# A change to a kernel

A Trainium2 kernel in raw Bass. Each change is traced through the code before it is run; then its result is given, and at the end why.

## The inputs

From the reference program:

~~~python
kernel_name = 'mk_gnn_ffn_d2_gnn_r16_70a71f'
~~~

The reference program's inputs, by name, type and shape:

~~~text
x: float32 [6250, 256]
src: int32 [100000]
dst: int32 [100000]
edge_attr_64: float32 [100000, 64]
L0_gnn_u: float32 [64, 128]
L0_gnn_W1: float32 [448, 512]
L0_gnn_b1: float32 [512]
L0_gnn_W2: float32 [512, 256]
L0_gnn_b2: float32 [256]
L0_ffn_Wr: float32 [256, 8]
L0_ffn_br: float32 [8]
L0_ffn_W1: float32 [8, 256, 512]
L0_ffn_b1: float32 [8, 512]
L0_ffn_W2: float32 [8, 512, 256]
L0_ffn_b2: float32 [8, 256]
L0_ffn_gamma: float32 [256]
L0_ffn_beta: float32 [256]
L1_gnn_W: float32 [256, 256]
L1_ffn_gate_w: float32 [256, 8]
L1_ffn_gate_b: float32 [8]
L1_ffn_w1: float32 [8, 256, 1024]
L1_ffn_b1: float32 [8, 1024]
L1_ffn_w2: float32 [8, 1024, 256]
L1_ffn_b2: float32 [8, 256]
~~~

## The kernel

This version passes the check below. Parts that the changes do not touch are left out, as marked.

~~~python
import concourse.bass as bass
from concourse import mybir
from contextlib import ExitStack
NODES, EDGES, D, DE, DG = 6250, 100000, 256, 64, 128
P = 125
T, ET = NODES // P, EDGES // P
GT = 2
G, N = T // GT, GT * P
EB = 10
B = ET // EB
K = 5
HID0, HID1, HID2 = 512, 512, 1024
E, CAP = 8, 977
# ... lines 14 to 42 left out
assert GA * NK >= KD
FARM = 131072.0
WN = 96
# ... lines 46 to 51 stand in the diff
NV = 4
NS = 4
FAR = 65536.0
# ... lines 55 to 68 left out
class Steps:
    def __init__(self, sem=None):
        self.sem, self.base, self.k = sem, 0, 0
    def up(self):
        self.k += 1
        return 1
    def value(self):
        return self.base + self.k
def in_turns(eng, steps, body, total, head, tail, unit, first=0):
    per = 0
    for g in range(first, first + head):
        had = steps.value()
        body(g)
        per = steps.value() - had
    start = steps.value()
    with eng.Fori((first + head) // unit, (total - tail) // unit) as i:
        for s in range(unit):
            g = i * unit + s
            steps.base, steps.k = start + (g - first - head) * per, 0
            body(g, s)
            assert steps.k == per
    steps.base, steps.k = start + (total - tail - first - head) * per, 0
    for g in range(total - tail, total):
        body(g)
# ... lines 93 to 99 left out
def build(nc, a, out):
# ... lines 101 to 103 left out
    with ctx:
        def sb(name, shape, dt=f32):
            return ctx.enter_context(nc.sbuf_tensor(name, shape, dt))
        def sem(name):
            return ctx.enter_context(nc.semaphore(name))
# ... lines 109 to 131 left out
        xh = sb("xh", [P, 2, GT, D])
        xTg = area("xTg", [128, 2, 2, N])
        yb = sb("yb", [P, 2, GT, D])
        wk_area = sb("wk", [P, 2 * GT * D])
        wk = wk_area[:, :].rearrange("p (s t d) -> p s t d", s=2, t=GT)
        ends = area("ends", [128, 2 * 8 * N])
        KEPT = 3 * ET
# ... lines 139 to 143 left out
        ident = sb("ident", [128, 128])
        before = sb("before", [P, P])
        ones_all = sb("ones", [128, P])
# ... lines 147 to 161 left out
        stat = sb("stat", [P, 2, GT, 6])
# ... lines 163 to 169 left out
        stat5 = sb("stat5", [P, 5, 6])
        mv5 = sb("mv5", [P, 5, 2])
        mv1 = sb("mv1", [P, T, 2])
# ... lines 173 to 176 left out
        dis = sb("dis", [P, T])
# ... lines 178 to 193 left out
        gw = sb("gw", [128, 2, E])
# ... lines 195 to 197 left out
        ps = ctx.enter_context(nc.psum_tensor("ps", [128, 8, 512], f32))
# ... lines 199 to 202 left out
        S, o = cut(big, P, o, 2 * EB * P)
# ... lines 204 to 206 left out
        S = S.rearrange("p (s t q) -> p s t q", s=2, t=EB)
# ... lines 208 to 271 left out
        h0_whole = ends[:, 0:2 * 8 * N].rearrange("p (s m n) -> p s m n", s=2, m=8)
        h0_lo = over("h0_lo", "ends", 0, [128, 2, 8, N])
# ... lines 274 to 276 left out
        h_row = wk_area[:, GT * D:2 * GT * D].rearrange("p (t d) -> p t d", t=GT)
# ... lines 278 to 281 left out
        accT = big[:, 0:2 * NB].rearrange("p (c n) -> p c n", c=2)
# ... lines 283 to 294 left out
        hT_flat = hT[:, :, :, :].rearrange("p s m n -> p (s m n)")
        h_in_r = over("h_in_r", "hT", 0, [128, 3, 2, D])
        dst_sel, o = cut(hT_flat, BR, 3 * 2 * D, 2 * 720)
        dst_sel = dst_sel.bitcast(bf16).rearrange("p (s q) -> p s q", s=2)
        kept_dst, o = cut(hT_flat, BR, o, KS)
        at_words, o = cut(hT_flat, 1, o, NHB)
        at_words = at_words.bitcast(i32)
        range_words, o = cut(hT_flat, 1, o, len(RANGES) + 1)
        range_words = range_words.bitcast(i32)
        assert o <= 4000
        kept_lo = xTg[:, :, :, :].rearrange("p a c n -> p (a c n)")[:, 0:KS]
        idx4 = idx_a[:, :, :].rearrange("p s (j k) -> p (s j) k", j=2)
        tab_in = ends[:, 2800:2800 + 2 * ND * TB + ND]
# ... lines 308 to 314 left out
        slot_token, slot_none, slot_from, slot_to = (wk_area[0:P, k * E * ST:(k + 1) * E * ST] for k in range(4))
        slot_from, slot_to = slot_from.bitcast(u32), slot_to.bitcast(u32)
        gate = big[0:P, 8240:8240 + 10 * T * E].rearrange("p (k q) -> p k q", k=10)
# ... lines 318 to 323 stand in the diff
        XE = -(-2 * ST * XW // 8) * 8
        assert XE + 2 * HID2 + 8 * D <= 8240
# ... lines 326 to 335 left out
        xT_hi = over("xT_hi", "xTg", 0, [128, 2, 2, N])
# ... lines 337 to 348 left out
        s_dve, s_pool = sem("dve_steps"), sem("pool_steps")
# ... lines 350 to 378 left out
        s_onto, s_offs, s_gk, s_pair, s_acc = sem("window_select_set"), sem("window_offsets_set"), [sem(f"half_block_gathered{i}") for i in range(4)], sem("window_sums_in_psum"), sem("window_sums_added")
        s_idx = sem("step_indices_set")
# ... lines 381 to 387 stand in the diff
        s_xe, s_wE = [sem(f"slot_rows_in{i}") for i in range(2)], [sem(f"wE_in{i}") for i in range(2)]
        s_t5, s_t5hi, s_t5lo = sem("slots_T_in_psum"), sem("slots_T_hi"), sem("slots_T_lo")
# ... lines 390 to 398 left out
        s_accT, ACCT = s_cmm, G
        s_upd, UPD = s_h0, 4 * G
        s_hplo, HPLO = s_h1, 2 * G
        s_endk, ENDK = s_raw, 32
        s_tabs, TABS = s_t1, G
# ... lines 404 to 418 left out
        def _(sp):
            steps = Steps()
# ... lines 421 to 432 left out
            def load_hidden(g, s=None):
                s = g % 2 if s is None else s
# ... lines 435 to 466 left out
            sp.dma_start(ends_kept, ends[0:P, 0:KEPT]).then_inc(s_kept, 16)
# ... lines 468 to 484 left out
            def store_h(g, s=None):
                if isinstance(g, int) and g == G - 2:
                    sp.wait_ge(s_oB, G)
                    sp.dma_start(ends[0:P, 0:KEPT], ends_kept).then_inc(s_back, 16)
# ... lines 489 to 532 left out
            def store_x3(g, s=None):
                s = g % 2 if s is None else s
                n = bass.ds(g * GT, GT)
                sp.wait_ge(s_upd, UPD + g + 1)
# ... lines 537 to 546 left out
            sp.wait_ge(s_upd, UPD + 1)
# ... lines 548 to 566 left out
        def _(act):
# ... lines 568 to 572 left out
            def low_column(b):
# ... lines 574 to 581 left out
                act.activation(to_row[k], pos[:, n], ACT.Copy).then_inc(s_col, 1)
# ... lines 583 to 597 left out
            act.dma_start(gw[:, :, :], a["L1_ffn_gate_w"].rearrange("(c p) e -> p c e", p=128)).then_inc(s_cst, 16)
# ... lines 599 to 611 left out
            def T0_copy(g, s):
                act.wait_ge(s_t0, g + 1)
                act.activation(xTg[:, s], ps[:, s, 0:2 * N].rearrange("p (c n) -> p c n", c=2), ACT.Copy).then_inc(s_t0e, 1)
# ... lines 615 to 640 left out
            def place_kept(c, part):
# ... lines 642 to 645 left out
                with act.Fori(*KEEP_PARTS[part]) as h:
                    first = act.value_load(first_words[0:1, bass.ds(c * TB + h, 1)], min_val=0, max_val=KD - CAPS[c])
                    first = nc.s_assert_within(first, 0, KD - CAPS[c], skip_runtime_bounds_check_because="a bucket starts at a tile of its chunk")
                    act.activation(to[:, :, bass.ds(h, 1), o_:o_ + CAPS[c]].rearrange("p c a k -> p c (a k)"), keep[:, :, bass.ds(first, CAPS[c])], ACT.Copy).then_inc(s_kset, 1)
# ... lines 650 to 661 left out
            def aT_copy(g, s):
                act.wait_ge(s_aT, g + 1)
                act.activation(aT[:, s], ps[0:DE, 6, s * N:(s + 1) * N], ACT.Copy).then_inc(s_aTe, 1)
# ... lines 665 to 697 left out
            def x_hi(g, s):
                if not (isinstance(g, int) and g < 2):
                    act.wait_ge(s_hB, g * 4 - 4)
                act.activation(xB_hi[:, s], xnT[:, :, bass.ds(g * N, N)], ACT.Copy).then_inc(s_xhi, 1)
            def T2_copy(g, s):
                act.wait_ge(s_t2, g + 1)
                act.activation(xTg[:, s], ps[:, 0, 0:2 * N].rearrange("p (c n) -> p c n", c=2), ACT.Copy).then_inc(s_t2e, 1)
# ... lines 705 to 713 left out
            def hidden0(g, s):
                def hi(i):
                    act.wait_ge(s_hBe, g * 4 + (i + 1))
                    act.activation(h_hi[:, s, 2 * i:2 * i + 2, :], h0_whole[:, s, 2 * i:2 * i + 2, :], ACT.Copy).then_inc(s_hBhi, 1)
# ... lines 718 to 727 left out
            def ln1_again(g, s):
                if not (isinstance(g, int) and g < 2):
                    act.wait_ge(s_yr, YR + g - 1)
                for t in range(GT):
                    n = bass.ds(g * GT + t, 1)
                    i_ = act.activation(yb[:, s, t, :], x[:, n, :].rearrange("p a d -> p (a d)"), ACT.Identity, bias=ln1_bias[:, n], scale=rstd1[:, n])
                i_.then_inc(s_z, 1)
            def ffn0(g, s=None):
                fixed = isinstance(g, int)
                s = g % 2 if s is None else s
# ... lines 738 to 751 left out
            for k in range(2):
                h = slice(k * HID1, (k + 1) * HID1)
                act.activation(wB1_hi[:, :, h], wB1[:, :, h], ACT.Copy).then_inc(s_wBhi, 1)
            x_hi(0, 0)
            for k in range(2):
                h = slice(4 * k, 4 * k + 4)
                act.activation(wB2_hi[:, h, :], wB2[:, h, :], ACT.Copy, scale=wcol[:, k:k + 1]).then_inc(s_wBhi, 1)
# ... lines 759 to 761 left out
            in_turns(act, steps, ffn0, G, 4, 3, 2)
# ... lines 763 to 765 left out
            def sources(hb, slot, gathers):
                if not (isinstance(hb, int) and hb < 4):
                    act.wait_ge(s_gk[slot], gathers * (16 * HW))
                act.activation(idx4[:, slot, :], src_f[:, bass.ds((HB0 + hb) * HW, HW)], ACT.Copy).then_inc(s_idx, 1)
# ... lines 770 to 777 left out
            def adjacency_copy(r, q, i):
                w, s = RANGES[r][0], q % 2
                act.wait_ge(s_adj, ADJ + q + 12 * i + 1)
# ... lines 781 to 790 stand in the diff
                    if not (isinstance(hb, int) and hb >= NHB):
                        select_nodes(hb, (m + 2) % 4)
# ... lines 793 to 800 left out
            def msg_copy(b, s=None):
                s = b % 2 if s is None else s
                act.wait_ge(s_mmm, b + 1)
                if not (isinstance(b, int) and b < 2):
# ... lines 805 to 814 stand in the diff
                for k in range(K):
                    for c in range(8):
# ... lines 817 to 827 stand in the diff
                act.activation(weight_piece(k, w1_hi[es], w2_hi[es]), weight_piece(k, w1E[:, es], w2E[:, es]), ACT.Copy).then_inc(s_whi, 1)
            def T5_hi(q, s):
                act.wait_ge(s_t5, q + 1)
                act.activation(xT_hi[:, s], ps[:, s, 0:2 * N].rearrange("p (c n) -> p c n", c=2), ACT.Copy).then_inc(s_t5hi, 1)
            def hidden5(q, s, es):
                fixed = isinstance(q, int)
                def hi(i):
                    act.wait_ge(s_h5e, q * 4 + (i + 1))
                    act.activation(h_hi[:, s, 2 * i:2 * i + 2, :], h_whole[:, 2 * i:2 * i + 2, :], ACT.Copy).then_inc(s_hhi, 1)
# ... lines 837 to 848 left out
            def expert(e, es=None):
                last = isinstance(e, int) and e == E - 1
                es = e % 2 if es is None else es
# ... lines 852 to 870 left out
            in_turns(act, steps, expert, E, 2, 2, 2)
        @block.gpsimd
        def _(pool):
            steps = Steps()
            nc.gpsimd.memset(ident[:, :], 0.0).then_inc(s_pool, steps.up())
            nc.gpsimd.memset(not_first[:, :], 0.0).then_inc(s_pool, steps.up())
            nc.gpsimd.memset(before[:, :], 0.0).then_inc(s_pool, steps.up())
            nc.gpsimd.memset(ones_all[:, :], 1.0).then_inc(s_pool, steps.up())
# ... lines 879 to 922 left out
            nc.gpsimd.tensor_tensor(dis[:, :], deg[:, :], neg_half[:, :], ALU.pow).then_inc(s_pool, steps.up())
            pool.wait_ge(s_pool, steps.value())
            nc.gpsimd.tensor_tensor(dis[:, :], dis[:, :], has[:, :], ALU.mult).then_inc(s_dis, 1)
# ... lines 926 to 929 left out
            def hidden0_lo(g, s, quarters):
                for i in quarters:
                    m = slice(2 * i, 2 * i + 2)
                    pool.wait_ge(s_hBhi, g * 4 + (i + 1))
                    nc.gpsimd.tensor_tensor(h0_lo[:, s, m, :], h0_whole[:, s, m, :], h_hi[:, s, m, :].bitcast(f32), ALU.subtract).then_inc(s_hBlo, 1)
            def h_lo_part(g):
                pool.wait_ge(s_hrow, g + 1)
                nc.gpsimd.tensor_tensor(h_part_r[:, :, 1], h_row, h_part_r[:, :, 0].bitcast(f32), ALU.subtract).then_inc(s_hplo, 1)
# ... lines 938 to 991 left out
            def hidden_lo(q, s):
                if not (isinstance(q, int) and q < 2):
                    pool.wait_ge(s_o5, q - 1)
                for i in range(4):
                    m = slice(2 * i, 2 * i + 2)
                    pool.wait_ge(s_hhi, q * 4 + (i + 1))
                    nc.gpsimd.tensor_tensor(h_lo[:, s, m, :], h_whole[:, m, :], h_hi[:, s, m, :].bitcast(f32), ALU.subtract).then_inc(s_hlo, 1)
# ... lines 999 to 1037 left out
        def _(dve):
            v = nc.vector
            st = Steps(s_dve)
            unsorted = Steps(s_dvf)
            def settle(c=st):
                dve.wait_ge(c.sem, c.value())
            def settle_fixed():
                settle()
                dve.nop(nofuse=True)
# ... lines 1047 to 1062 left out
            def positions(c):
# ... lines 1064 to 1067 left out
                total, full, rest, tiles, rows, starts = (bk_one[:, i:i + 1] for i in range(6))
# ... lines 1069 to 1091 left out
                v.tensor_tensor(bk_cnt, bk_ends[:, 1:TB + 1], bk_ends[:, 0:TB], ALU.subtract).then_inc(s_hist, 1)
# ... lines 1093 to 1101 left out
                v.scalar_tensor_tensor(tiles, rest, 0.0, full, ALU.is_gt, ALU.add).then_inc(s_dve, st.up())
                settle()
                v.tensor_scalar(rows, tiles, float(BR), None, ALU.mult).then_inc(s_hist, 1)
                dve.wait_ge(s_histp, 3 * c + 2)
                base = ps[0:P, 5, 64:64 + TB]
                v.scalar_tensor_tensor(base, ps[0:P, 5, 0:TB], -1.0 - FAR, bk_ends[:, 0:TB], ALU.add, ALU.subtract).then_inc(s_dve, st.up())
# ... lines 1108 to 1110 left out
                v.tensor_tensor(count, count, base.unsqueeze(2).to_broadcast([P, TB, n]), ALU.add).then_inc(s_dve, st.up())
# ... lines 1112 to 1143 left out
            v.tensor_scalar(step_off[:, 0:1], step_off[:, 0:1], 512.0 - PB * CW, float(CW), ALU.mult, ALU.add).then_inc(s_dve, st.up())
            settle()
            v.tensor_scalar(step_off[0:1, 0:1], step_off[0:1, 0:1], 0.0, None, ALU.mult).then_inc(s_dve, st.up())
# ... lines 1147 to 1163 stand in the diff
            for c in range(4, len(CB)):
                positions(c)
            dve.wait_ge(s_raw, 32)
# ... lines 1167 to 1172 left out
            for c in range(ND):
                b_ = EB * CFIRST[FIRST_OF[c]]
                v.tensor_scalar(windows[:, 2 * CFIRST[c]:2 * (CLAST[c] + 1)], dst_f[0:1, b_:b_ + 1].to_broadcast([1, 2 * CB[c]]),
# ... lines 1176 to 1185 left out
            v.tensor_tensor(not_dst.rearrange("p (b k) -> p b k", k=HW), ps[0:P, 3, 0:2 * B].unsqueeze(2).to_broadcast([P, 2 * B, HW]),
                            dst_f.rearrange("p (b k) -> p b k", k=HW), ALU.subtract).then_inc(s_dve, st.up())
# ... lines 1188 to 1195 left out
            def count_hot(q, s):
# ... lines 1197 to 1199 left out
                v.tensor_tensor(ohh[:, s], hi_near.unsqueeze(1).to_broadcast([P, CT, T]),
                                hi[:, n].unsqueeze(2).to_broadcast([P, CT, T]), ALU.is_equal).then_inc(s_dve, st.up())
                v.tensor_tensor(ohl[:, s], lo_near[0:P, 0:P].unsqueeze(1).to_broadcast([P, CT, P]),
                                lo[:, n].unsqueeze(2).to_broadcast([P, CT, P]), ALU.is_equal).then_inc(s_csel, 1)
            def ln0_rows(g, s=None):
                s = g % 2 if s is None else s
# ... lines 1206 to 1216 left out
            v.tensor_scalar(in_order[:, :], ps[0:1, 4, 16:17], bk_ge[0:1, 250:251], float(EDGES), ALU.subtract, ALU.is_equal).then_inc(s_sched, 1)
# ... lines 1218 to 1222 left out
            def sorted_hot(g, s=None, kept=True):
# ... lines 1224 to 1229 left out
                v.tensor_tensor(node_hot[:, s % 2], lo_near.unsqueeze(1).to_broadcast([BR, GA, BR]),
                                rows2[:, s, :, CW:CW + 1].to_broadcast([BR, GA, BR]), ALU.is_equal).then_inc(s_hot2, 1)
# ... lines 1232 to 1245 left out
            def rows_to_add(s, col, rows, done, c=st):
                v.tensor_tensor(SL, S[:, s], not_first[:, :].unsqueeze(1).to_broadcast([P, EB, P]), ALU.mult).then_inc(c.sem, c.up())
# ... lines 1248 to 1265 left out
            def ln_stats(rows, s, stat_, mv_, var_, ready, meanwhile=None):
                dve.nop(nofuse=True)
                for t in range(GT):
                    v.bn_stats(stat_[:, s, t, :], rows(t)).then_inc(s_dve, st.up())
# ... lines 1270 to 1272 left out
                for t in range(GT):
                    v.bn_aggr(mv_[:, s, t, :], stat_[:, s, t, :]).then_inc(s_dve, st.up())
# ... lines 1275 to 1291 left out
            def mlp(g, s=None):
# ... lines 1293 to 1298 left out
                xs = x[:, bass.ds(g * GT, GT), :]
                dve.wait_ge(s_o0, g + 1)
                v.tensor_tensor(yb[:, s], ps[0:P, 4 + s, :].rearrange("p (t d) -> p t d", t=GT),
                                b2A[:, :].unsqueeze(1).to_broadcast([P, GT, D]), ALU.add).then_inc(s_o0e, 1)
                dve.wait_ge(s_o0e, g + 1)
                v.tensor_tensor(xs, xs, yb[:, s], ALU.add).then_inc(s_dve, st.up())
# ... lines 1305 to 1307 left out
                v.tensor_copy(mv1[:, bass.ds(g * GT, GT), :], mv2[:, s]).then_inc(s_dve, st.up())
# ... lines 1309 to 1313 left out
            v.scalar_tensor_tensor(ln1_bias[:, :], mv1[:, :, 0:1].rearrange("p t a -> p (t a)"), -1.0, rstd1[:, :], ALU.mult, ALU.mult).then_inc(s_lnb, 1)
# ... lines 1315 to 1321 left out
            def less_max(dst, src_, n):
                v.tensor_reduce(rt[:, 9, 6:7], src_, AX, ALU.max).then_inc(s_dve, st.up())
                settle()
                v.tensor_scalar(dst, src_, rt[:, 9, 6:7], None, ALU.subtract).then_inc(s_e1, 1)
# ... lines 1326 to 1346 left out
            v.tensor_scalar(rt[:, 10, 0:2], rt[:, 13, 0:2], rt[:, 13, 0:1], None, ALU.subtract).then_inc(s_e1, 1)
# ... lines 1348 to 1356 left out
            def x_lo(g, s):
                dve.wait_ge(s_xhi, g + 1)
                v.tensor_tensor(xB_lo[:, s], xnT[:, :, bass.ds(g * N, N)], xB_hi[:, s].bitcast(f32), ALU.subtract).then_inc(s_xlo, 1)
            for k in range(2):
                h = slice(k * HID1, (k + 1) * HID1)
                dve.wait_ge(s_wBhi, k + 1)
                v.tensor_tensor(wB1_lo[:, :, h], wB1[:, :, h], wB1_hi[:, :, h].bitcast(f32), ALU.subtract).then_inc(s_wBlo, 1)
            x_lo(0, 0)
            for k in range(2):
                h = slice(4 * k, 4 * k + 4)
                dve.wait_ge(s_wBhi, k + 3)
                v.scalar_tensor_tensor(wB2_lo[:, h, :], wB2[:, h, :], wcol[:, k:k + 1], wB2_hi[:, h, :].bitcast(f32), ALU.mult, ALU.subtract).then_inc(s_wBlo, 1)
            x_lo(1, 1)
            x_lo(2, 0)
            def ffn0(g, s=None):
                fixed = isinstance(g, int)
                s = g % 2 if s is None else s
                xs = x[:, bass.ds(g * GT, GT), :]
# ... lines 1375 to 1386 left out
                v.tensor_tensor(xs, xs, wide(beta), ALU.add).then_inc(s_dve, st.up())
# ... lines 1388 to 1402 left out
                for t in range(GT):
                    i_ = v.tensor_scalar(xh[:, s, t, :], x[:, bass.ds(g * GT + t, 1), :].rearrange("p a d -> p (a d)"),
                                         mv2[:, s, t, 0:1], rstd2[:, s, t:t + 1], ALU.subtract, ALU.mult)
                i_.then_inc(s_x2, 1)
            in_turns(dve, st, ffn0, G, 2, 3, 2)
            def add_window(hb, s):
                word = dve.value_load(at_words[0:1, bass.ds(hb, 1)], min_val=0, max_val=NODES)
                word = nc.s_assert_within(word, 0, NODES, skip_runtime_bounds_check_because="a window starts at a node")
                rows = accT[:, :, bass.ds(word, WN)]
# ... lines 1412 to 1415 left out
            def add_range(r):
                w = RANGES[r][0]
                word = dve.value_load(range_words[0:1, r:r + 1], min_val=0, max_val=NB - w)
                word = nc.s_assert_within(word, 0, NB - w, skip_runtime_bounds_check_because="a range is set to end at NB at most")
                dve.wait_ge(s_prod, PROD + (r + 1) * TB)
                dve.wait_ge(s_acc, 16 * (r + 1) - (r < len(RANGES) - 1))
                for c in range(2):
                    rows = accT[:, c, bass.ds(word, w)]
# ... lines 1424 to 1426 left out
            def select_edges(r, h, q, i):
# ... lines 1428 to 1431 left out
                v.tensor_tensor(node_sel[:, s, 0:n, :], near[:, 0:BR].unsqueeze(1).to_broadcast([BR, n, BR]),
                                kept_lo[:, bass.ds(h * n + KEPT_AT[r], n)].unsqueeze(2).to_broadcast([BR, n, BR]), ALU.is_equal)
                v.tensor_tensor(dst_sel[:, s, 0:n * w].rearrange("p (k w) -> p k w", w=w), near[:, 0:w].unsqueeze(1).to_broadcast([BR, n, w]),
                                dst_rel[:, bass.ds(h * n + REL_AT[r], n)].unsqueeze(2).to_broadcast([BR, n, w]), ALU.is_equal).then_inc(s_dsel2, 1)
# ... lines 1436 to 1442 left out
            sorted_ = Steps(s_tabs)
            sorted_.base = TABS
# ... lines 1445 to 1450 stand in the diff
                    v.tensor_scalar(range_words[0:1, r:r + 1], base[0:1, :], float(off), None, ALU.add).then_inc(s_tabs, sorted_.up())
                    v.tensor_scalar(less_base[:, r:r + 1], base, -1.0, -(FARM + off + 1.0), ALU.mult, ALU.add).then_inc(s_tabs, sorted_.up())
                for k, (r, c) in enumerate(MADD):
                    v.tensor_tensor(to_rel[k], tab_in[:, c * TB:(c + 1) * TB].unsqueeze(2).to_broadcast([BR, TB, CAPS[c]]),
                                    iota_f[:, 0:CAPS[c]].unsqueeze(1).to_broadcast([BR, TB, CAPS[c]]), ALU.is_gt).then_inc(s_tabs, sorted_.up())
                settle(sorted_)
                for k, (r, c) in enumerate(MADD):
                    v.tensor_scalar(to_rel[k], to_rel[k], FARM, less_base[:, r:r + 1], ALU.mult, ALU.add).then_inc(s_tabs, sorted_.up())
                settle(sorted_)
                for k, (r, c) in enumerate(MADD):
                    o_ = sum(CAPS[j] for j in RANGES[r][1] if j < c)
                    n = STEP_TILES[r]
                    v.tensor_tensor(dst_rel[:, REL_AT[r]:REL_AT[r] + TB * n].rearrange("p (h k) -> p h k", h=TB)[:, :, o_:o_ + CAPS[c]],
                                    kept_dst[:, KEPT_AT[r]:KEPT_AT[r] + TB * n].rearrange("p (h k) -> p h k", h=TB)[:, :, o_:o_ + CAPS[c]],
                                    to_rel[k], ALU.add).then_inc(s_tabs, sorted_.up())
                settle(sorted_)
                for r in range(len(RANGES)):
                    select_edges(r, 0, r * TB, 0)
                    if r:
                        add_range(r - 1)
# ... lines 1471 to 1484 stand in the diff
                    xs = x[:, n, :].rearrange("p a d -> p (a d)")
                    i_ = v.scalar_tensor_tensor(xs, acc[:, n, :].rearrange("p a d -> p (a d)"), dis[:, n], xs, ALU.mult, ALU.add)
                i_.then_inc(s_upd, 1)
            def msg_select(b, s, turn):
                c = unsorted
# ... lines 1490 to 1496 left out
                v.tensor_tensor(S[:, s], rowb[:, s], col.unsqueeze(2).to_broadcast([P, EB, P]), ALU.is_equal).then_inc(c.sem, c.up())
                settle(c)
                rows_to_add(s, col, idx_b[:, s, :], s_dsel, c)
            def sum_tables(g, s, turn):
                c = unsorted
                dve.wait_ge(s_drow[s], turn * (16 * K) + 16 * (B // 2))
                for k in range(1, K):
                    o_ = acc[:, bass.ds(g * GT, GT), :] if k == K - 1 else yb[:, s]
                    v.tensor_tensor(o_, tab[:, s, 0] if k == 1 else yb[:, s], tab[:, s, k], ALU.add).then_inc(
# ... lines 1506 to 1510 left out
            v.memset(big[:, 0:2 * NB], 0.0).then_inc(s_dve, st.up())
            settle()
# ... lines 1513 to 1519 stand in the diff
                by_turns(msg_select, (0, B), unsorted)
                by_turns(sum_tables, (0, G - 1), unsorted)
# ... lines 1522 to 1529 stand in the diff
                v.tensor_tensor(o_, i0, i1, op).then_inc(s_dve, st.up())
                settle()
# ... lines 1532 to 1536 left out
                settle()
            def per_token(k):
                return g50[:, k, :].unsqueeze(2).to_broadcast([P, T, E])
# ... lines 1540 to 1549 stand in the diff
            red(g50[:, 0, :], gate3[:, 0], ALU.max)
            v.tensor_tensor(gate3[:, 1], gate3[:, 0], per_token(0), ALU.subtract).then_inc(s_gate, 1)
            dve.wait_ge(s_e1x, 4)
            red(g50[:, 1, :], gate3[:, 1], ALU.add)
            red(g50[:, 2, :], gate3[:, 1], ALU.max)
# ... lines 1555 to 1557 left out
            tt(gate3[:, 2], gate3[:, 1], per_token(2), ALU.is_ge)
            ts(gate3[:, 3], gate3[:, 2], -float(E), float(E), ALU.mult, ALU.add)
            tt(gate3[:, 4], gate3[:, 3], per_expert(e_iota[:, :]), ALU.add)
            red(g50[:, 4, :], gate3[:, 4], ALU.min)
            v.tensor_tensor(gate3[:, 5], per_expert(e_iota[:, :]), per_token(4), ALU.is_equal).then_inc(s_gate, 1)
# ... lines 1563 to 1567 left out
            for e in range(E):
                v.tensor_tensor_scan(gate3[:, 9, :, e], gate3[:, 8, :, e], gate3[:, 7, :, e], 0.0, ALU.mult, ALU.add).then_inc(s_dve, st.up())
            settle()
            tt(gate3[:, 9], gate3[:, 9], gate3[:, 7], ALU.subtract)
            tt(gate3[:, 9], gate3[:, 9], gate3[:, 6], ALU.add)
            tt(gate3[:, 9], gate3[:, 9], gate3[:, 5], ALU.mult)
            red(g50[:, 5, :], gate3[:, 9], ALU.add)
            ts(g50[:, 6, :], g50[:, 5, :], float(CAP), None, ALU.is_lt)
            ts(tile_end, e_iota[:, :], float(P), None, ALU.mult)
            tt(gate3[:, 9], g50[:, 5, :].unsqueeze(2).to_broadcast([P, T, ST]), tile_end.unsqueeze(1).to_broadcast([P, T, ST]), ALU.is_ge)
            red(g50[:, 7, :], gate3[:, 9], ALU.add)
# ... lines 1579 to 1582 left out
            tt(g50[:, 11, :], g50[:, 9, :], g50[:, 6, :], ALU.mult)
            v.tensor_scalar(g50[:, 12, :], n_iota[:, :], 1.0, None, ALU.add).then_inc(s_gate, 1)
            dve.wait_ge(s_gate, 4)
            for c in range(T // EB):
# ... lines 1587 to 1590 left out
                v.tensor_tensor(hi_, lo_iota[:, 1:1 + E * ST].unsqueeze(1).to_broadcast([P, EB, E * ST]),
                                g50[:, 11, n].unsqueeze(2).to_broadcast([P, EB, E * ST]), ALU.is_equal).then_inc(s_dve, st.up())
                v.tensor_tensor(lo_, lo_iota[:, 0:P].unsqueeze(1).to_broadcast([P, EB, P]),
                                g50[:, 10, n].unsqueeze(2).to_broadcast([P, EB, P]), ALU.is_equal).then_inc(s_dve, st.up())
                settle()
                v.tensor_tensor(hi_, hi_, g50[:, 12, n].unsqueeze(2).to_broadcast([P, EB, E * ST]), ALU.mult).then_inc(s_hot, 1)
# ... lines 1597 to 1603 left out
            def split_weights(e, es, k):
                piece = weight_piece(k, w1E[:, es], w2E[:, es])
                dve.wait_ge(s_whi, e * 4 + (k + 1))
                v.tensor_tensor(weight_piece(k, w1_lo[:, es], w2_lo[:, es]), piece, weight_piece(k, w1_hi[es], w2_hi[es]).bitcast(f32),
                                ALU.subtract).then_inc(s_wlo, 1)
            def T5_lo(q, s):
                dve.wait_ge(s_t5hi, q + 1)
                v.tensor_tensor(xT_lo[:, s], ps[:, s, 0:2 * N].rearrange("p (c n) -> p c n", c=2), xT_hi[:, s].bitcast(f32), ALU.subtract).then_inc(s_t5lo, 1)
# ... lines 1612 to 1618 left out
            def expert_out(e, es=None):
                fixed = isinstance(e, int)
                es = e % 2 if es is None else es
                for j in range(QE):
# ... lines 1623 to 1641 left out
                    v.tensor_tensor(r[:, 0], ps[0:P, 4 + s, :].rearrange("p (t d) -> p t d", t=GT),
                                    b2E[:, es, :].unsqueeze(1).to_broadcast([P, GT, D]), ALU.add).then_inc(s_dve, st.up())
# ... lines 1644 to 1673 left out
        def _(pe):
            steps = Steps()
            mm, tr = nc.tensor.matmul, nc.tensor.transpose
# ... lines 1677 to 1697 left out
            mm(ps[:, 3, 0:2 * B], ones[0:1, 0:1].to_broadcast([1, 128]), windows[:, :], start=True, stop=True).then_inc(s_schp, 1)
# ... lines 1699 to 1873 left out
            in_turns(pe, steps, ffn0, G, 4, 3, 2)
# ... lines 1875 to 1896 left out
            def products(r, q, i, first=False, last=False):
                w, s, slot = RANGES[r][0], q % 2, q % 3
                pe.wait_ge(s_adje, ADJE + q + 12 * i + 1)
                pe.wait_ge(s_hin[slot], HIN[slot] + 16 * (q // 3 + 1) + 64 * i)
                for c in range(2):
# ... lines 1902 to 1907 stand in the diff
                        q = r * TB + k + 1
# ... lines 1909 to 1914 stand in the diff
                    if r:
                        pe.wait_ge(s_radd, RADD + r)
                    turns(pe, r, sum_turn)
                    products(r, r * TB + TB - 1, 0, last=True)
# ... lines 1919 to 1927 stand in the diff
                for j in range(2):
                    pe.wait_ge(s_gk[2 * s + j], turns * (16 * HW))
                if not first:
                    pe.wait_ge(s_mcp, b)
# ... lines 1932 to 1942 stand in the diff
                msg_sums(0, 0, 1, first=True)
                msg_sums(1, 1, 1)
                with pe.Fori(1, B // 2) as i:
# ... lines 1946 to 1973 stand in the diff
            for c in range(T // EB):
                pe.wait_ge(s_hot, c + 1)
# ... lines 1976 to 1979 left out
            def T5(q, s):
# ... lines 1981 to 1983 left out
                for t in range(GT):
                    for c in range(2):
                        i_ = tr(ps[:, s, c * N + t * P:c * N + (t + 1) * P], xh[:, s, t, c * 128:(c + 1) * 128], ident[0:P, 0:P])
# ... lines 1987 to 2012 left out
            def expert(e, es=None):
                last = isinstance(e, int) and e == E - 1
                es = e % 2 if es is None else es
# ... lines 2016 to 2048 left out
~~~

## The check

Each version is built for the chip and then run in the instruction-level simulator with its race detector on. The run must end, and the outputs must be finite and agree with the reference within bounds. A version can fail by a data race, a semaphore race, a deadlock, NaN or inf, wrong values, a read of memory that it has not written, or a refusal by the build. The simulator fills memory that was never written with NaN and refuses most reads of bytes that still belong to an earlier tile. The race detector takes semaphore waits and drains, with what follows from them, as order. Queue order serves between TensorE's matmuls and transposes, except in the row-tile case below; on another engine it does not order a compute instruction's write after an earlier compute instruction's read, whatever the distance. It also counts as data races, when nothing orders them, two engines on one PSUM bank and 32-partition quadrant, reads included; two matmuls from different row tiles of one tiling mode into one bank and quadrant; and two Pool instructions in which different Q7 cores both read or both write the same 16 partitions, the cores being counted from each operand's start partition. A wait on an engine's compute instruction covers its earlier compute instructions. Most reads of SBUF or PSUM bytes last written under another tensor's name are refused, padding included.

## Change 1, to the kernel above

~~~diff
--- before.py
+++ after.py
@@ -46,6 +46,7 @@
 HB0 = 2 * DB
 NHB = 2 * B - HB0
 NB = NODES + 128
+IW = 128 + E
 FIRST_OF_RANGE = tuple(min(r for r in range(len(RANGES)) if c in RANGES[r][1]) for c in range(ND))
 MADD = tuple((r, c) for r in range(len(RANGES)) for c in RANGES[r][1])
 WP = GA // 2
@@ -318,6 +319,11 @@
         gate3 = gate.rearrange("p k (t e) -> p k t e", t=T)
         g50 = xg[:, :, :, :].rearrange("p s t d -> p (s t d)")[:, 0:16 * T].rearrange("p (k t) -> p k t", k=16)
         prob = row3[:, :, PROB - D]
+        acc_gate = wk_area[0:P, 0:2 * T * E].rearrange("p (t c e) -> p t c e", t=T, c=2)
+        x_gate = yb[:, :, :, :].rearrange("p s t d -> p (s t d)")[:, 0:T * E]
+        x_now = xh[:, 0, 0, :]
+        xT1 = ends[:, KEPT:KEPT + 2 * P].rearrange("p (c n) -> p c n", c=2)
+        id_gw = hT_flat[:, 3608:3608 + 2 * IW].rearrange("p (c n) -> p c n", c=2)
         tile_end, gate_sum = g50[:, 14, 0:E], g50[:, 15, 0:E]
         from_idx = idx_a[:, :, 0:ST]
         out_idx = idx_b[:, :, 0:ST]
@@ -381,7 +387,7 @@
         s_dvf, s_branch, s_fzd, s_fs = sem("dve_steps_unsorted"), sem("branch_zeros_set"), sem("node_tables_zeroed"), sem("node_tables_summed")
         s_drow = [sem(f"dst_rows_then_tables_in{i}") for i in range(2)]
         s_mt = [sem(f"msg_scattered{k}") for k in range(K)]
-        s_v3, s_r3, s_t3, s_t3e, s_l3 = sem("ln3_var"), sem("ln3_rstd"), sem("x3_T_in_psum"), sem("x3_T_in_sbuf"), sem("gate_in_psum")
+        s_v3, s_r3, s_t3, s_t3e, s_l3 = sem("ln3_var"), sem("ln3_rstd"), sem("x_T_in_psum"), sem("x_T_in_sbuf"), sem("gate_parts_set")
         s_gate, s_grk = sem("gate_args_probs_onehot_slots"), sem("gate_ranks_then_tokens_in_psum")
         s_rows, s_prob = [sem(f"x3_rows_written{i}") for i in range(2)], sem("probabilities_written")
         s_hot, s_from = sem("slot_onehots_set"), sem("slot_indices_set")
@@ -781,10 +787,27 @@
                 if not (isinstance(i, int) and q + 12 * i < 2):
                     act.wait_ge(s_prod, PROD + q + 12 * i - 1)
                 act.activation(adj[:, s, 0:w], ps[:, 2 + s, 0:w], ACT.Copy).then_inc(s_adje, 1)
+            def gate_tile(w):
+                act.wait_ge(s_t3, w + 1)
+                if not (isinstance(w, int) and w == 0):
+                    act.activation(x_gate[:, bass.ds(w * E - E, E)], ps[0:P, 7, 2 * P:2 * P + E], ACT.Copy)
+                if not (isinstance(w, int) and w == T - 1):
+                    act.activation(x_now, x[:, bass.ds(w + 1, 1), :].rearrange("p a d -> p (a d)"), ACT.Copy)
+                i_ = act.activation(xT1, ps[:, 7, 0:2 * P].rearrange("p (c n) -> p c n", c=2), ACT.Copy)
+                i_.then_inc(s_t3e, 1)
+            def last_gate_tile():
+                act.wait_ge(s_t3, T + 1)
+                act.activation(x_gate[:, (T - 1) * E:T * E], ps[0:P, 7, 2 * P:2 * P + E], ACT.Copy)
             def copy_turn(r, i):
                 for m in range(4):
                     for k in range(3 * m, 3 * m + 3):
                         adjacency_copy(r, r * TB + k + 1, i)
+                    w = r * 16 + i * 4 + m - 1
+                    if r < 3 or (r == 3 and isinstance(i, int) and w < T):
+                        if not (isinstance(w, int) and w < 0):
+                            gate_tile(w)
+                    elif r == 3 and isinstance(w, int) and w == T:
+                        last_gate_tile()
                     hb = r * 16 + i * 4 + m + 2
                     if not (isinstance(hb, int) and hb + 1 >= NHB):
                         sources(hb + 1, (m + 3) % 4, r * 4 + i + (m + 3) // 4)
@@ -805,10 +828,20 @@
                     for k in range(K):
                         act.wait_ge(s_mt[k], 16 * EB // K * (b - 1))
                 act.activation(ms[:, s].rearrange("p (h t) d -> p h (t d)", h=5), ps[0:P, 0:5, :], ACT.Copy).then_inc(s_mcp, 1)
+            def acc_gate_copy(g, s=None):
+                s = g % 2 if s is None else s
+                act.wait_ge(s_accT, ACCT + g + 1)
+                act.activation(acc_gate[:, bass.ds(g * GT, GT)], ps[0:P, 2 * s:2 * s + 2, 0:2 * IW].rearrange("p t (c n) -> p t c n", c=2)[:, :, :, 128:IW], ACT.Copy).then_inc(s_l3, 1)
+            def gate_copy(g, s=None):
+                s = g % 2 if s is None else s
+                act.wait_ge(s_t3, g + 1)
+                act.activation(xTg[:, s], ps[:, 2 + s, 0:2 * N].rearrange("p (c n) -> p c n", c=2), ACT.Copy).then_inc(s_t3e, 1)
             act.wait_ge(s_sched, 1)
             act.wait_ge(s_back, 64)
             with act.If_eq(act.to_reg(act.value_load(in_order[0:1, 0:1], min_val=0, max_val=1)), 1):
+                act.activation(x_now, x[:, 0, :], ACT.Copy).then_inc(s_t3e, 1)
                 in_order_copies()
+                in_turns(act, Steps(), acc_gate_copy, G, 2, 1, 2)
             with act.Else():
                 act.wait_ge(s_branch, 1)
                 z2 = hT[0:P, 0, :, :].rearrange("p m n -> p (m n)")
@@ -817,11 +850,7 @@
                         act.dma_start(node_sum[k].rearrange("(p t) d -> p (t d)", p=P)[:, c * 1632:(c + 1) * 1632], z2[:, 0:1632]).then_inc(s_fzd, 16)
                 in_turns(act, steps, msg_copy, B, 2, 2, 2)
                 act.wait_ge(s_fzd, 16 * 8 * K)
-            def gate_copy(g, s=None):
-                s = g % 2 if s is None else s
-                act.wait_ge(s_t3, g + 1)
-                act.activation(xTg[:, s], ps[:, 2 + s, 0:2 * N].rearrange("p (c n) -> p c n", c=2), ACT.Copy).then_inc(s_t3e, 1)
-            in_turns(act, steps, gate_copy, G, 4, 3, 2)
+                in_turns(act, Steps(), gate_copy, G, 4, 3, 2)
             act.wait_ge(s_gate, 1)
             act.activation(gate[:, 1, :], gate[:, 1, :], ACT.Exp).then_inc(s_e1x, 1)
             def split_weights(e, es, k):
@@ -1147,17 +1176,18 @@
             settle()
             for c in range(4):
                 positions(c)
-            def x_stats(b, s=None):
+            def x_stats(b, s=None, c=st):
                 tiles = b * 5
                 dve.nop(nofuse=True)
                 for t in range(5):
-                    v.bn_stats(stat5[:, t, :], x[:, bass.ds(tiles + t, 1), :].rearrange("p a d -> p (a d)")).then_inc(s_dve, st.up())
-                settle_fixed()
+                    v.bn_stats(stat5[:, t, :], x[:, bass.ds(tiles + t, 1), :].rearrange("p a d -> p (a d)")).then_inc(c.sem or s_dve, c.up())
+                settle(c)
+                dve.nop(nofuse=True)
                 for t in range(5):
-                    v.bn_aggr(mv5[:, t, :], stat5[:, t, :]).then_inc(s_dve, st.up())
-                settle()
-                v.tensor_copy(mv1[:, bass.ds(tiles, 5), :], mv5[:, :, :]).then_inc(s_dve, st.up())
-                settle()
+                    v.bn_aggr(mv5[:, t, :], stat5[:, t, :]).then_inc(c.sem or s_dve, c.up())
+                settle(c)
+                v.tensor_copy(mv1[:, bass.ds(tiles, 5), :], mv5[:, :, :]).then_inc(c.sem or s_dve, c.up())
+                settle(c)
             dve.wait_ge(s_x, 16 * (T // EB))
             in_turns(dve, st, x_stats, T // 5, 2, 0, 2)
             v.tensor_scalar(rstd1[:, :], mv1[:, :, 1:2].rearrange("p t a -> p (t a)"), EPS, None, ALU.add).then_inc(s_v0, 1)
@@ -1445,6 +1475,9 @@
             def in_order_sums():
                 v.tensor_copy(near[:, 0:2 * P], iota_f[:, :]).then_inc(s_tabs, sorted_.up())
                 v.tensor_scalar(near[:, 2 * P:4 * P], iota_f[:, :], 2.0 * P, None, ALU.add).then_inc(s_tabs, sorted_.up())
+                for c in range(2):
+                    v.tensor_copy(id_gw[:, c, 0:128], ident[:, :]).then_inc(s_tabs, sorted_.up())
+                    v.tensor_copy(id_gw[:, c, 128:IW], gw[:, c, :]).then_inc(s_tabs, sorted_.up())
                 v.tensor_copy(at_words, windows[0:1, HB0:2 * B]).then_inc(s_tabs, sorted_.up())
                 for r, (w, chunks, off) in enumerate(RANGES):
                     base = tab_in[:, 2 * ND * TB + chunks[0]:2 * ND * TB + chunks[0] + 1]
@@ -1471,14 +1504,27 @@
                     turns(dve, r, select_turn)
                 add_window(NHB - 1, (NHB - 1) % 2)
                 add_range(len(RANGES) - 1)
+            def ln3_stats(g, s):
+                dve.wait_ge(s_upd, UPD + g + 1)
+                dve.nop(nofuse=True)
+                for t in range(GT):
+                    v.bn_stats(stat[:, s, t, :], x[:, bass.ds(g * GT + t, 1), :].rearrange("p a d -> p (a d)")).then_inc(s_tabs, sorted_.up())
+                settle(sorted_)
+                dve.nop(nofuse=True)
+                for t in range(GT):
+                    v.bn_aggr(mv1[:, g * GT + t, :], stat[:, s, t, :]).then_inc(s_tabs, sorted_.up())
+            def x3_stats(b, s=None):
+                x_stats(b, s, unsorted)
             def add_sums(g, s=None):
                 s = g % 2 if s is None else s
                 dve.wait_ge(s_accT, ACCT + g + 1)
                 for t in range(GT):
                     n = bass.ds(g * GT + t, 1)
-                    xs = x[:, n, :].rearrange("p a d -> p (a d)")
-                    i_ = v.scalar_tensor_tensor(xs, ps[0:P, s, t * D:(t + 1) * D], dis[:, n], xs, ALU.mult, ALU.add)
+                    xs = x[:, n, :].rearrange("p a (c d) -> p (a c) d", c=2)
+                    i_ = v.scalar_tensor_tensor(xs, ps[0:P, 2 * s + t, 0:2 * IW].rearrange("p (c n) -> p c n", c=2)[:, :, 0:128], dis[:, n], xs, ALU.mult, ALU.add)
                 i_.then_inc(s_upd, 1)
+                if not (isinstance(g, int) and g == 0):
+                    ln3_stats(g - 1, 1 - s)
             def add_rows(g, s=None):
                 for t in range(GT):
                     n = bass.ds(g * GT + t, 1)
@@ -1513,7 +1559,10 @@
             dve.wait_ge(s_back, 64)
             with dve.If_eq(dve.to_reg(dve.value_load(in_order[0:1, 0:1], min_val=0, max_val=1)), 1):
                 in_order_sums()
-                in_turns(dve, Steps(), add_sums, G, 2, 1, 2)
+                for g in range(G):
+                    add_sums(g, g % 2)
+                ln3_stats(G - 1, (G - 1) % 2)
+                settle(sorted_)
             with dve.Else():
                 dve.wait_ge(s_hrow, G)
                 v.memset(hT[:, 0, :, :], 0.0).then_inc(s_branch, 1)
@@ -1522,8 +1571,12 @@
                 sum_tables(G - 1, 0, G // 2 + 1)
                 dve.wait_ge(s_fs, G)
                 in_turns(dve, Steps(), add_rows, G, 2, 1, 2)
-            dve.wait_ge(s_upd, UPD + G)
-            in_turns(dve, st, x_stats, T // 5, 2, 0, 2)
+                dve.wait_ge(s_upd, UPD + G)
+                in_turns(dve, unsorted, x3_stats, T // 5, 2, 0, 2)
+                v.memset(acc_gate, 0.0).then_inc(unsorted.sem, unsorted.up())
+                dve.wait_ge(s_l3, G)
+                v.tensor_copy(x_gate, ps[0:P, 6, 0:T * E]).then_inc(unsorted.sem, unsorted.up())
+                settle(unsorted)
             v.tensor_scalar(rstd1[:, :], mv1[:, :, 1:2].rearrange("p t a -> p (t a)"), EPS, None, ALU.add).then_inc(s_v3, 1)
             v.tensor_copy(row3[:, :, 0:1], mv1[:, :, 0:1]).then_inc(s_dve, st.up())
             def tt(o_, i0, i1, op):
@@ -1540,10 +1593,12 @@
             def per_expert(r):
                 return r.unsqueeze(1).to_broadcast([P, T, E])
             dve.wait_ge(s_l3, G)
-            v.tensor_copy(gate_sum, ps[0:P, 7, 0:E]).then_inc(s_dve, st.up())
-            settle()
+            v.tensor_copy(gate_sum, ps[0:P, 5, 0:E]).then_inc(s_dve, st.up())
+            tt(gate3[:, 6], acc_gate[:, :, 0, :], acc_gate[:, :, 1, :], ALU.add)
+            tt(gate3[:, 6], gate3[:, 6], dis[:, :].unsqueeze(2).to_broadcast([P, T, E]), ALU.mult)
+            tt(gate3[:, 2], x_gate.rearrange("p (t e) -> p t e", t=T), gate3[:, 6], ALU.add)
             tt(gate3[:, 1], row3[:, :, 0:1].to_broadcast([P, T, E]), per_expert(gate_sum), ALU.mult)
-            tt(gate3[:, 0], ps[0:P, 6, 0:T * E].rearrange("p (t e) -> p t e", t=T), gate3[:, 1], ALU.subtract)
+            tt(gate3[:, 0], gate3[:, 2], gate3[:, 1], ALU.subtract)
             dve.wait_ge(s_r3, 1)
             tt(gate3[:, 0], gate3[:, 0], row3[:, :, 1:2].to_broadcast([P, T, E]), ALU.mult)
             tt(gate3[:, 0], gate3[:, 0], per_expert(gb[:, :]), ALU.add)
@@ -1902,6 +1957,19 @@
                     for k in range(2):
                         i_ = mm(ps[:, c, 0:w], h_in_r[:, slot, k, c * 128:(c + 1) * 128], adj[:, s, 0:w], start=(first and k == 0), stop=(last and k == 1))
                 i_.then_inc(s_prod, 1)
+            def gate_tile(w):
+                fixed = isinstance(w, int)
+                pe.wait_ge(s_t3e, w + 1)
+                if not (fixed and w == 0):
+                    for c in range(2):
+                        i_ = mm(ps[0:P, 7, 2 * P:2 * P + E], xT1[:, c, :], gw[:, c, :], start=(c == 0), stop=(c == 1))
+                if not (fixed and w == T):
+                    for c in range(2):
+                        i_ = tr(ps[:, 7, c * P:(c + 1) * P], x_now[:, c * 128:(c + 1) * 128], ident[0:P, 0:P])
+                i_.then_inc(s_t3, 1)
+            def gate_sums():
+                for c in range(2):
+                    mm(ps[0:P, 5, 0:E], ones_all[:, :], gw[:, c, :], start=(c == 0), stop=(c == 1))
             def sum_turn(r, i):
                 for m in range(4):
                     for k in range(3 * m, 3 * m + 3):
@@ -1909,6 +1977,9 @@
                         adjacency(r, q, i)
                         products(r, q - 1, i, first=(isinstance(i, int) and i == 0 and k == 0))
                     window_sums(r * 16 + i * 4 + m, m, r * 4 + i + 1)
+                    w = r * 16 + i * 4 + m
+                    if r < 3 or (r == 3 and isinstance(i, int) and w <= T):
+                        gate_tile(w)
             def in_order_sums():
                 for r in range(len(RANGES)):
                     adjacency(r, r * TB, 0)
@@ -1919,9 +1990,10 @@
             def sums_T(g, s):
                 if g >= 2:
                     pe.wait_ge(s_upd, UPD + g - 1)
+                    pe.wait_ge(s_l3, g - 1)
                 for t in range(GT):
                     for c in range(2):
-                        i_ = tr(ps[0:P, s, t * D + c * 128:t * D + (c + 1) * 128], accT[:, c, g * N + t * P:g * N + (t + 1) * P], ident[:, :])
+                        i_ = mm(ps[0:P, 2 * s + t, c * IW:(c + 1) * IW], accT[:, c, g * N + t * P:g * N + (t + 1) * P], id_gw[:, c, :], start=True, stop=True)
                 i_.then_inc(s_accT, 1)
             def msg_sums(b, s, turns, first=False):
                 pe.wait_ge(s_dsel, b + 1)
@@ -1932,11 +2004,29 @@
                 for i in range(EB):
                     i_ = mm(ps[0:P, i // 2, (i % 2) * D:(i % 2 + 1) * D], S[:, s, i, :], mg[:, s, i, :], start=True, stop=True)
                 i_.then_inc(s_mmm, 1)
+            def T3(g, s):
+                pe.wait_ge(s_upd, UPD + g + 1)
+                if not (isinstance(g, int) and g < 2):
+                    pe.wait_ge(s_t3e, g - 1)
+                for t in range(GT):
+                    for c in range(2):
+                        i_ = tr(ps[:, 2 + s, c * N + t * P:c * N + (t + 1) * P], x[:, g * GT + t, c * 128:(c + 1) * 128], ident[0:P, 0:P])
+                i_.then_inc(s_t3, 1)
+            def gate_mm(g):
+                s = g % 2
+                if g < G - 1:
+                    T3(g + 1, 1 - s)
+                pe.wait_ge(s_t3e, g + 1)
+                for t in range(GT):
+                    for c in range(2):
+                        i_ = mm(ps[0:P, 6, (g * GT + t) * E:(g * GT + t + 1) * E], xTg[:, s, c, t * P:(t + 1) * P], gw[:, c, :], start=(c == 0), stop=(c == 1))
+                i_.then_inc(s_l3, 1)
             pe.wait_ge(s_hrow, G)
             with pe.If_eq(pe.to_reg(pe.value_load(in_order[0:1, 0:1], min_val=0, max_val=1)), 1):
                 in_order_sums()
                 pe.wait_ge(s_acc, NHB)
                 pe.wait_ge(s_radd, RADD + len(RANGES))
+                gate_sums()
                 for g in range(G):
                     sums_T(g, g % 2)
             with pe.Else():
@@ -1946,28 +2036,10 @@
                     msg_sums(i * 2, 0, i + 1)
                     msg_sums(i * 2 + 1, 1, i + 1)
                 pe.wait_ge(s_mcp, B)
-            def T3(g, s):
-                pe.wait_ge(s_upd, UPD + g + 1)
-                if not (isinstance(g, int) and g < 2):
-                    pe.wait_ge(s_t3e, g - 1)
-                for t in range(GT):
-                    for c in range(2):
-                        i_ = tr(ps[:, 2 + s, c * N + t * P:c * N + (t + 1) * P], x[:, g * GT + t, c * 128:(c + 1) * 128], ident[0:P, 0:P])
-                i_.then_inc(s_t3, 1)
-            def gate_mm(g):
-                s = g % 2
-                if g < G - 1:
-                    T3(g + 1, 1 - s)
-                pe.wait_ge(s_t3e, g + 1)
-                for t in range(GT):
-                    for c in range(2):
-                        i_ = mm(ps[0:P, 6, (g * GT + t) * E:(g * GT + t + 1) * E], xTg[:, s, c, t * P:(t + 1) * P], gw[:, c, :], start=(c == 0), stop=(c == 1))
-                i_.then_inc(s_l3, 1)
-            for c in range(2):
-                mm(ps[0:P, 7, 0:E], ones_all[:, :], gw[:, c, :], start=(c == 0), stop=(c == 1))
-            T3(0, 0)
-            for g in range(G):
-                gate_mm(g)
+                gate_sums()
+                T3(0, 0)
+                for g in range(G):
+                    gate_mm(g)
             pe.wait_ge(s_gate, 3)
             mm(ps[0:P, 2, 0:T * E], before[:, :], gate[:, 5, :], start=True, stop=True)
             mm(ps[0:P, 3, 0:T * E], ones[:, :], gate[:, 5, :], start=True, stop=True).then_inc(s_grk, 1)
~~~

### Trace

1. Hunks in order.
- `IW = 128 + E` = 136.
- New views: `acc_gate` (`wk` 0:800), `x_gate` (`yb` 0:400), `x_now` (`xh[:,0,0,:]`), `xT1` (`ends` 2400:2650), `id_gw` (`hT_flat` 3608:3880).
- `s_t3`, `s_t3e`, `s_l3` renamed.
- ScalarE `gate_tile`, `last_gate_tile`: read bank 7, write `x_gate`, `x_now`, `xT1`; called in `copy_turn`.
- ScalarE `acc_gate_copy`: reads banks `2*s:2*s+2`, increments `s_l3`; first `x_now` copy.
- `gate_copy` moves into the Else branch.
- `x_stats` takes a counter.
- VectorE fills `id_gw`.
- `ln3_stats` added; `add_sums` reads bank `2*s+t`.
- `add_sums` unrolled.
- Else branch: statistics, `acc_gate` zeroed, bank 6 copied to `x_gate`.
- Gate logits from `acc_gate`, `dis`, `x_gate`; `gate_sum` from bank 5.
- TensorE `gate_tile` (bank 7), `gate_sums` (bank 5).
- `sum_turn` calls `gate_tile`.
- `sums_T`: matmul with `id_gw` into banks 0 to 3, new wait on `s_l3`.
- `T3`, `gate_mm` move into the Else branch.

2. The bank 7 handshake. Do the counts of `s_t3` and `s_t3e` meet? ScalarE's first copy sets `s_t3e` = 1. TensorE w=0 (r=0, i=0, m=0) waits for 1, transposes tile 0, `s_t3` = 1. ScalarE skips w=-1 at m=0; at m=1, w=0 waits `s_t3` ≥ 1, copies tile 1 to `x_now` and bank 7 to `xT1`, `s_t3e` = 2. Middle: TensorE w=20 waits 21, multiplies tile 19, transposes tile 20, `s_t3` = 21; ScalarE w=20 stores columns 152:160 of `x_gate`. End: r=3, i=0 gives TensorE w=48, 49, 50 and ScalarE w=47, 48, 49, then 50 = T for `last_gate_tile`. `s_t3e` ends at 1+50 = 51, which TensorE w=50 waits for; `s_t3` ends at 51 = T+1. `turns` is left out; `isinstance(i, int) and i == 0` in `sum_turn` points to a fixed first turn. The counts agree.

3. Order inside that handshake. TensorE's writes to bank 7 follow `pe.wait_ge(s_t3e, w + 1)`; the increment sits on ScalarE's last instruction and covers the two before it. ScalarE's overwrites of `x_now` and `xT1` follow `act.wait_ge(s_t3, w + 1)`, set on the last transpose, which covers the matmuls reading `xT1`. The two engines strictly alternate on the bank. Which banks `window_sums` uses is left out.

4. Accumulation bits. In bank 7 the pair `start=(c == 0)`, `stop=(c == 1)` on columns 250:258 completes before the transposes issue, and those overwrite columns 0:250. The Trainium skill, "PSUM — Partial Sum Buffer", states that a first matmul clears bits and not data, so the gate columns survive. Likewise in `sums_T` both matmuls carry `start=True` on columns 0:136 and 136:272, within the 512 of a bank. Values are intact.

5. `last_gate_tile` has no increment. Is the read of `x_gate` in `tt(gate3[:, 2], ...)` ordered? It follows `dve.wait_ge(s_l3, G)`, raised by `acc_gate_copy(24)`, a later ScalarE instruction, and such a wait covers earlier ones. `gate_sums` now writes bank 5, so it does not meet this last read of bank 7.

6. ScalarE reads `x` tiles 0 to 49 while `add_sums` later rewrites `x`. `add_sums(0)` waits `s_accT`, raised by `sums_T(0)`, issued after TensorE waited `s_t3e` ≥ 51. The last read of `x` is at w=48, beneath that count. The write follows every read.

7. First writers under each name. `xT1` is written on 128 partitions through `ends`, between `KEPT` = 2400 and `tab_in` at 2800, after `act.wait_ge(s_back, 64)`. `id_gw` is written in full, 128 + 8 columns per `c`, through `hT_flat`; its increments go to `s_tabs`, settled before `select_edges`, and TensorE reaches `sums_T` only after `s_acc` and `s_radd`, which follow VectorE's later work. Whether the cuts of `hT_flat` end below 3608 depends on `KS`, which is left out. `acc_gate` gets tiles 2g, 2g+1 for g = 0, 1, 2..23 (`Fori(1, 12)`), 24: all 50. Earlier readers of `wk` and `yb` are left out.

8. Banks 0 to 3 in the sorted branch. TensorE `sums_T(g)` ends with `i_.then_inc(s_accT, 1)`. Two consumers wait on that one increment:
- VectorE: `dve.wait_ge(s_accT, ACCT + g + 1)`, then reads `ps[0:P, 2 * s + t, 0:2 * IW]...[:, :, 0:128]`.
- ScalarE: `act.wait_ge(s_accT, ACCT + g + 1)`, then reads `ps[0:P, 2 * s:2 * s + 2, 0:2 * IW]...[:, :, :, 128:IW]`.

For g=0 both wait for 26 and read banks 0 and 1, partitions 0 to 124, all four quadrants. For g=1 both wait for 27 and read banks 2 and 3. For g=24 both wait for 50 and read banks 0 and 1. Does anything order the two? `add_sums` and `acc_gate_copy` stand complete in the diff. `add_sums` never waits on `s_l3`; `acc_gate_copy` never waits on `s_upd`. A chain through TensorE does not help: `sums_T(g)` waits `s_upd` ≥ UPD+g-1 and `s_l3` ≥ g-1, which cover group g-2 only. VectorE's first wait on `s_l3` in this branch comes after the whole loop. The Trainium skill, "PSUM — Partial Sum Buffer", states that a ScalarE read with a VectorE read on one bank and quadrant collides even on disjoint columns, and the check counts that pair as a data race. For contrast, `T5_lo` reads its bank only after `dve.wait_ge(s_t5hi, q + 1)`. Here the two reads are unordered in every group, first at g=0.

9. TensorE's reuse of those banks: `sums_T(2)` waits `s_upd` ≥ UPD+1 and `s_l3` ≥ 1, both readers of group 0. That side is sound, and no cycle forms, since each consumer of group g waits on TensorE's `sums_T(g)`, whose own waits on the consumers cover group g-2 only.

10. `ln3_stats`. It reads `x` after `dve.wait_ge(s_upd, UPD + g + 1)`. `bn_stats` into `stat[:, s]` overwrites what `bn_aggr` of group g-2 read; `settle(sorted_)` in group g-1 counts those increments. The closing `settle(sorted_)` precedes the read of `mv1` for `rstd1`. The removed wait `s_upd` ≥ UPD+G is replaced by the one in `ln3_stats(24)`, value UPD+25.

11. Final logits. `gate` lies at `big` 8240:12240, inside `accT` (0:12756); its first write follows `s_l3` ≥ 25, hence `s_accT` = 50, hence every matmul reading `accT`. `gate_sums` precedes `sums_T` on TensorE, so the same chain covers bank 5. The sum x·gw + dis·(acc·gw) equals the old product on the updated `x`, up to rounding. Each VectorE instruction has at most one PSUM input.

12. Else branch. `gate_sums`, `T3` and `gate_mm` follow `pe.wait_ge(s_mcp, B)`; `s_t3`, `s_t3e` and `s_l3` each reach 25 as before. Bank 6 is copied after `s_l3` ≥ G, and `settle(unsorted)` covers the zeroed `acc_gate`. No fault is found there. The lines deciding `in_order` for these inputs are partly left out.

13. Weighing. Steps 2 to 7 and 9 to 12 give no build refusal, deadlock or unwritten read on the printed lines. Step 8 gives a fault that holds on every schedule once the sorted branch runs, the branch this change reworks: ScalarE and VectorE read banks 0 and 1 with no order between them at group 0. The forecast is a data race by PSUM bank conflict; a pass would need the inputs to take the Else branch.

Verdict before the run: it fails with a data race (chance of passing: 10 in 100).

### Result

The version failed with a data race.

~~~text
PsumBankConflict: PSUM bank conflict (core 0): Activation READ(ps) and the earlier DVE READ(ps) both use PSUM bank 0, partitions 0-31, and nothing orders them: the earlier instruction is DVE instruction #2120 and engine Activation is only synchronized with DVE instructions through #2119.
Prior Instruction I-15784 : DVE TensorScalarPtr wait:S[counts_in_psum]>=26 out=[dt.float32@x_set:[[12800, 125], [1, 256]]] in=[dt.float32@ps_set:[[4096, 125], [136, 2], [1, 128]], dt.float32@dis_set:[[50, 125], [1, 1]], dt.float32@x_set:[[12800, 125], [1, 256]]] op0=AluOpType.mult reverse0=False op1=AluOpType.add reverse1=False apply_transpose=False is_tensor_scalar_addr=False is_scalar_tensor_tensor=True is_tensor_tensor_scan=False negate_second_output=False 
Current Instruction I-6882 : ACT Activation wait:S[counts_in_psum]>=26 out=[dt.float32@wk_set:[[1024, 125], [1, 32]]] in=[dt.float32@ps_set+128:[[4096, 125], [512, 2], [136, 2], [1, 8]], 0, 1, 0] func=ActivationFunctionType.Copy  update:S[gate_parts_set]++1
~~~

## Trying a fix

Step 8 of the trace found this fault: at group 0 both reads wait for `counts_in_psum` >= 26, and Activation is synchronized through DVE #2119, short of #2120's read of bank 0. One consumer must wait for the other; `s_upd` already marks the end of VectorE's reads.

~~~diff
--- before.py
+++ after.py
@@ -832,4 +832,5 @@
                 s = g % 2 if s is None else s
                 act.wait_ge(s_accT, ACCT + g + 1)
+                act.wait_ge(s_upd, UPD + g + 1)
                 act.activation(acc_gate[:, bass.ds(g * GT, GT)], ps[0:P, 2 * s:2 * s + 2, 0:2 * IW].rearrange("p t (c n) -> p t c n", c=2)[:, :, :, 128:IW], ACT.Copy).then_inc(s_l3, 1)
             def gate_copy(g, s=None):
~~~

ScalarE now reads a group's two banks only after the last `add_sums` instruction on them. The next VectorE read of those banks follows `sums_T(g+2)`, which waits for `s_l3` at g+1, so the other direction is closed too. VectorE waits on nothing of ScalarE inside the loop, so no cycle forms. The remaining risk is a hidden fault in later code, such as an earlier reader of `wk` in a left-out line. Chance of passing: 86 in 100.

The patched version passed the check.

The pass confirms that ordering ScalarE's read after VectorE's closes the conflict, and no further fault showed; the patched version was not run on a chip. The patch cures the fault. It gives up any overlap of the two engines' reads of one group, but keeps the whole change. `act.wait_ge(s_accT, ACCT + g + 1)` and, in `sums_T`, `pe.wait_ge(s_upd, UPD + g - 1)` are now implied by other waits and could go (not run). Inside the loop VectorE does wait on ScalarE through `sums_T`, though only for the copy two groups back, so it still holds that no cycle forms.

## Why change 1 failed

The rule that decides the case is the check's own: two engines on one PSUM bank and 32-partition quadrant need an order between them, reads included. A shared wait on the TensorE matmul orders each reader after the write and leaves the readers unordered. Before the change `add_sums` had the same wait, but `acc_gate_copy` did not exist, so VectorE was the only reader of that result.

The Trainium skill, "PSUM — Partial Sum Buffer", adds that such a collision raises error 1004 with mostly wrong data. On a chip the values read would be at risk whenever the two reads overlap in time (not run).

The trace in hindsight. Step 8 decided it. Steps 2, 3, 7 and 12 rested partly on left-out lines: `turns`, the banks of `window_sums`, `KS` and the earlier readers of `wk` and `yb`, and `in_order`. The message settles the last, since `acc_gate_copy` runs in the sorted branch alone. The patched version keeps the bank 7 handshake and the views `id_gw`, `xT1`, `x_gate` and `acc_gate` unchanged and passes, so those doubts close for the simulator. The Else branch of step 12 is not run.

To carry over. When a change adds a second engine's access, read or write, to a PSUM bank and 32-partition quadrant that another engine uses, check that waits, direct or through a third engine, order the two accesses; a wait that both share on the TensorE semaphore is no such order, and disjoint columns do not excuse its absence.
